# A change to a kernel

A Trainium2 kernel in raw Bass. Each change is traced through the code before it is run; then its result is given, and at the end why.

## The inputs

From the reference program:

~~~python
kernel_name = 'mk_gnn_preln_d4_gnn_r8_bb0fb2'
~~~

The reference program's inputs, by name, type and shape:

~~~text
x: float32 [6250, 128]
src: int32 [100000]
dst: int32 [100000]
edge_attr_128: float32 [100000, 128]
L0_gnn_W: float32 [128, 128]
L0_gnn_att_src: float32 [128]
L0_gnn_att_dst: float32 [128]
L0_gnn_bias: float32 [128]
L1_gnn_Wq: float32 [4, 128, 128]
L1_gnn_Wk: float32 [4, 128, 128]
L1_gnn_gamma: float32 [512]
L1_gnn_beta: float32 [512]
L1_gnn_Wr: float32 [512, 128]
L1_gnn_br: float32 [512]
L1_gnn_Wo: float32 [128, 512]
L1_gnn_bo: float32 [128]
L2_gnn_W_node: float32 [128, 128]
L2_gnn_b_node: float32 [128]
L2_gnn_W_e1: float32 [128, 128]
L2_gnn_b_e1: float32 [128]
L2_gnn_W_e2: float32 [128, 128]
L2_gnn_b_e2: float32 [128]
L2_gnn_W_fc1: float32 [128, 128]
L2_gnn_b_fc1: float32 [128]
L2_gnn_W_fc2: float32 [128, 128]
L2_gnn_b_fc2: float32 [128]
L3_gnn_W1: float32 [128, 256]
L3_gnn_b1: float32 [256]
L3_gnn_W2: float32 [256, 128]
L3_gnn_b2: float32 [128]
~~~

## The kernel

This version passes the check below. Parts that the changes do not touch are left out, as marked.

~~~python
from contextlib import ExitStack
import numpy as np
import concourse.bass as bass
from concourse import mybir
P = 128
C = 8
RING = 4
RING0 = 24
OVER_HT = 6
# ... lines 10 to 16 stand in the diff
CW = 128
G4 = 4
GN = G4 * P
# ... lines 20 to 29 left out
I32 = mybir.dt.int32
ALU = mybir.AluOpType
ACT = mybir.ActivationFunctionType
AX = mybir.AxisListType
ENG = mybir.EngineType
ds = bass.ds
def padded(n_nodes, n_edges):
    nodes = -(-(n_nodes + CW) // GN) * GN
# ... lines 38 to 45 left out
class Chain:
    def __init__(self, eng, sem, before=0):
        self.eng, self.sem, self.before, self.n = eng, sem, before, 0
    def add(self, ins):
        ins.then_inc(self.sem, 1)
        self.n += 1
        return ins
    def wait(self):
        self.eng.wait_ge(self.sem, self.before + self.n)
    def step(self, ins):
        self.add(ins)
        self.wait()
    def close(self, count):
        self.wait()
# ... lines 60 to 70 left out
def make_constants(pool, m, chain, ready):
    ch = Chain(pool, chain)
# ... lines 73 to 75 left out
    ch.step(pool.affine_select(out=m.ident[:], in_=m.ident[:], compare_op=ALU.not_equal, fill=1.0,
                               base=0, pattern=[[-1, P]], channel_multiplier=1))
# ... lines 78 to 80 left out
def setup_phase(nc, k, m, early):
    T, NP, N = k.T, k.NP, k.N
    with ExitStack() as ctx:
        sb = lambda n, s, d: ctx.enter_context(nc.sbuf_tensor(n, s, d))
        sem = lambda n: new_semaphore(nc, m, n)
# ... lines 86 to 169 left out
    return next(n for n, (first, last) in enumerate(slabs(k)) if first <= g < last)
def load_x(sp, k, m, x_from, x_loaded):
    for n, (first, last) in enumerate(slabs(k)):
        cols = slice(first * G4, last * G4)
        sp.dma_start(m.x[:, cols, :], x_from.rearrange("(n p) d -> p n d", p=P)[:, cols, :]).then_inc(x_loaded[n], 16)
def keep_x(sp, k, m, x_to, n, x_kept):
    first, last = slabs(k)[n]
    cols = slice(first * G4, last * G4)
    sp.dma_start(x_to.rearrange("(n p) d -> p n d", p=P)[:, cols, :], m.x[:, cols, :]).then_inc(x_kept, 16)
def add_bias(pool, k, m, bias, x_loaded, biased):
    for n, (first, last) in enumerate(slabs(k)):
# ... lines 181 to 188 left out
def norm_phase(nc, k, m, name, table=None, x_from=None, x_kept=None, early=None, measured=True, product=None):
    NB, NG = k.NB, k.NG
# ... lines 191 to 194 left out
        sb = lambda n, s, d=F32: ctx.enter_context(nc.sbuf_tensor(name + n, s, d))
        sem = lambda n: new_semaphore(nc, m, name + n)
        ps = lambda n: ctx.enter_context(nc.psum_tensor(name + n, [P, 512], F32))
# ... lines 198 to 339 left out
    NG, NB = k.NG, k.NB
    with ExitStack() as ctx:
        sb = lambda n, s, d: ctx.enter_context(nc.sbuf_tensor("at_" + n, s, d))
        sem = lambda n: new_semaphore(nc, m, "at_" + n)
        ps = lambda n: ctx.enter_context(nc.psum_tensor("at_" + n, [P, 512], F32))
# ... lines 345 to 409 left out
    NB, T = k.NB, k.T
    L = 2 * C
    PER = 512 // C
    with ExitStack() as ctx:
        sb = lambda n, s, d: ctx.enter_context(nc.sbuf_tensor("lu_" + n, s, d))
        sem = lambda n: new_semaphore(nc, m, "lu_" + n)
        place = [sb(f"place{r}", [P, L * P], BF16) for r in range(4)]
# ... lines 417 to 422 left out
        block_ps, away_ps = [[ctx.enter_context(nc.psum_tensor(f"lu_{n}{b}", [P, L, PER], F32)) for b in range(2)] for n in ("ps", "away")]
# ... lines 424 to 505 left out
def segment_max_phase(nc, k, m, s_el, early):
    T = k.T
    TB, TAIL = T // P, T % P
    with ExitStack() as ctx:
        sb = lambda n, s, d: ctx.enter_context(nc.sbuf_tensor("sg_" + n, s, d))
        sem = lambda n: new_semaphore(nc, m, "sg_" + n)
# ... lines 512 to 519 left out
        rows = [sb(f"rows{n}", [P, TB + 1, P], F32) for n in range(3)]
# ... lines 521 to 606 left out
        self.chunk = turn * ring + self.r
# ... lines 608 to 612 left out
def steps(eng, k, w, count, body, ring=RING):
# ... lines 614 to 623 left out
def skewed(eng, count, place, slots, period=4):
# ... lines 625 to 637 left out
def woven(eng, count, place, slots_of, period, before=None):
# ... lines 639 to 657 left out
def over_chunks(eng, k, wide, body, ring=RING):
# ... lines 659 to 663 left out
def over_chunks_lagged(eng, k, wide, first, second, per_window=None, ring=RING):
# ... lines 665 to 673 left out
    else:
# ... lines 675 to 682 stand in the diff
        path(True)
def bases_of(eng, nc, k, table, chunk, w, most=None):
    if w is not None:
        return [w * CW] * C
    _, values = nc.values_load_multi_w_load_instructions(
        table[0:1, ds(chunk * C, C)], engines=(eng.engine,), min_val=0, max_val=k.N - 1 if most is None else most,
        skip_runtime_bounds_check_because="setup_phase bounds the bases, and takes this path only where the others fit")
    return values
# ... lines 691 to 699 left out
def wait_rows(eng, landed, uses):
    for part in landed:
        eng.wait_ge(part, uses * (16 * C // len(landed)))
# ... lines 703 to 710 left out
def gather_paced(pool, rows, idx, landed, table, turn, seen, ahead=None):
# ... lines 712 to 743 left out
    early.rows, early.begun = rows, begun
# ... lines 745 to 804 left out
def gather_by_window(pool, k, m, s, table):
    if s.early is not None:
        for landed in s.early.gathered:
            wait_rows(pool, landed, 1)
            pool.sem_inc(s.idx_seen, 1)
    def chunk_rows(at):
        idx = m.idx[0][:, at.r * C:(at.r + 1) * C]
        pool.wait_ge(s.rows_free[at.r], at.turn + 1)
        pool.sem_inc(s.idx_seen, 1)
        pool.tensor_copy(idx, m.src_idx[:, ds(at.chunk * C, C)]).then_inc(s.idx_ready, 1)
        pool.wait_ge(s.idx_ready, at.n + 1)
        pool.sem_inc(s.idx_seen, 1)
        gather_chunk(pool, m.rows[at.r], idx, s.gathered_w[at.r], table)
    over_chunks(pool, k, True, chunk_rows)
def gather_in_order(pool, k, m, s, table):
    first = 0 if s.early is None else 1
# ... lines 821 to 869 left out
    def one_turn(turn, b, count, following, first=False):
# ... lines 871 to 895 left out
    sb = lambda n, s, d: ctx.enter_context(nc.sbuf_tensor(name + n, s, d))
    sem = lambda n: new_semaphore(nc, m, name + n)
    s = Names()
    s.early = early
    s.rows = m.rows if onehot_width == CW else early.rows
# ... lines 901 to 909 left out
def onehot_view(s, wide, b):
    W = CW if wide else W_NARROW
    if wide and s.onehot_wide is not None:
        return s.onehot_wide[b].rearrange("p (t w) -> p t w", w=W)
    at = s.onehot[b] if len(s.onehot) == 2 else s.onehot[0]
    first = b * C * W if len(s.onehot) == 1 and not wide else 0
    return at[:, first:first + C * W].rearrange("p (t w) -> p t w", w=W)
def onehot_of(v, m, s, chunk, w, b):
    W = W_NARROW if w is None else CW
    view = onehot_view(s, w is not None, b)
    nodes = (m.iota_f if w is None else m.iota_w)[:, 0:W]
# ... lines 921 to 926 left out
def attention_edges(nc, k, m, acc, ad, early):
    STEPS = C + 7
    with ExitStack() as ctx:
        s, sb, sem = edge_resources(nc, m, ctx, "e0_", early=early, onehot_width=W_NARROW)
# ... lines 931 to 943 left out
        with nc.Block() as block:
# ... lines 945 to 960 left out
            def _(v):
# ... lines 962 to 966 left out
                def path(wide):
                    W = CW if wide else W_NARROW
# ... lines 969 to 995 left out
                    def add(at):
                        cols = ds(chunk_window(v, k, m, at), CW)
                        v.wait_ge(s.agg_ready, at.n + 1)
                        for n, (window, part) in enumerate(((acc[:, 0, cols], slice(0, P)), (acc[0:HALF, 1, cols], slice(0, HALF)),
                                                            (acc[HALF:P, 1, cols], slice(HALF, P)))):
                            v.tensor_tensor(window, window, agg[at.b][part, n * CW:(n + 1) * CW], ALU.add).then_inc(s.added, 1)
                        v.wait_ge(s.added, 3 * at.n + 3)
                        v.sem_inc(s.agg_free, 1)
                        v.sem_inc(s.rows_free[at.r], 1)
# ... lines 1005 to 1007 left out
            def _(pe):
                def path(wide):
                    W = CW if wide else W_NARROW
                    weights = weights_of[wide]
                    def sums(at):
# ... lines 1013 to 1026 left out
def reset_windows(v, m, chain):
    v.tensor_copy(m.iota_w[:], m.iota_f[:]).then_inc(chain, 1)
# ... lines 1029 to 1031 left out
        self.n, self.b, self.half, self.static = number, number % 2 if static else None, half, static
def rounds_of(k):
    count = k.NC // ROUND
    return count, k.NC - count * ROUND
def over_rounds(eng, k, body):
    count, rest = rounds_of(k)
# ... lines 1038 to 1041 left out
    with eng.Fori(0, loops) as i:
        for b in range(2):
            at = Round(i * 2 + 2 + b, i + 1, False)
            at.b = b
# ... lines 1046 to 1061 stand in the diff
        ps = lambda n, s: ctx.enter_context(nc.psum_tensor(name + n, s, F32))
        s = Names()
        acc = m.hT
        s.early, s.onehot_wide = None, None
# ... lines 1066 to 1103 stand in the diff
                def gather_round(at):
                    for j in range(GATHER):
# ... lines 1106 to 1109 left out
                        if at.static and at.n < 2:
                            first = (at.n * ROUND + j) * C
                            gather_paced(pool, slots[r], m.src_idx[:, first:first + C], s.gathered[r], table, at.half, s.idx_seen, ahead)
                        else:
# ... lines 1114 to 1122 stand in the diff
                        for j in range(GATHER):
                            wait_rows(pool, s.gathered[GATHER * b + j], at.half + at.b)
                            pool.sem_inc(s.idx_seen, 1)
                    pool.tensor_copy(idx[b][:, 0:count * C], m.src_idx[:, ds((at.n + 1) * (ROUND * C), count * C)]).then_inc(s.idx_ready, 1)
                def narrow():
                    def body(at):
                        gather_round(at)
                        if not (at.static and at.n == 0):
                            last = at.static and at.n == rounds - 1
# ... lines 1132 to 1134 left out
                    pool.wait_ge(s.idx_ready, rounds - 1)
                    pool.sem_inc(s.idx_seen, 1)
                    for j in range(rest):
                        r = GATHER * b + j
                        pool.wait_ge(s.rows_free[r], half + 1)
# ... lines 1140 to 1157 stand in the diff
                            act.wait_ge(part_left, 12)
                        if not (at.static and at.n < 2):
                            act.wait_ge(products, at.n - 1)
# ... lines 1161 to 1172 stand in the diff
                    v.sem_inc(free, 1)
                v.sem_inc(s.agg_free, 2)
# ... lines 1175 to 1182 stand in the diff
                    def add(at):
                        window = acc[:, ds(chunk_window(v, k, m, at), CW)]
                        v.wait_ge(s.agg_ready, at.n + 1)
                        v.tensor_tensor(window, window, agg[at.b][:, 0:CW], ALU.add).then_inc(s.added, 1)
# ... lines 1187 to 1215 stand in the diff
                                        m.iota_f[:, 0:W_NARROW].unsqueeze(1).to_broadcast([P, C, W_NARROW]),
                                        m.place_f[:, ds(chunk * C, C)].unsqueeze(2).to_broadcast([P, C, W_NARROW]),
                                        ALU.is_equal).then_inc(placed_ready, 1)
                    def add(n, b, parity, j):
                        g = n * GATHER + j
                        base = v.value_load(m.base_i[0:1, ds((n * ROUND + j) * C, 1)], min_val=0, max_val=k.N - 1)
                        window = acc[:, ds(base, CW)]
                        v.wait_ge(s.agg_ready, g + 1)
                        v.tensor_tensor(window, window, agg[parity][:, 0:CW], ALU.add).then_inc(s.added, 1)
                        v.wait_ge(s.added, g + 1)
# ... lines 1226 to 1239 stand in the diff
                        third = at.static and n < 2
# ... lines 1241 to 1262 stand in the diff
                    for half in range(2):
                        windows_of(rounds - 2, b, half)
                    for j in range(rest):
                        make(rounds, (b + j) % 2, j)
# ... lines 1267 to 1274 stand in the diff
                    def sums(at):
                        rel = tile_windows(pe, nc, k, m, at)
                        pe.wait_ge(s.agg_free, at.n + 1)
                        clear_bank(pe, m, agg[at.b], CW)
                        wait_rows(pe, arrived(s, at), at.turn + 1)
                        pe.wait_ge(onehot_ready, at.n + 1)
                        for t in range(C):
                            ins = pe.matmul(agg[at.b][:, ds(rel[t], CW)], s.rows[at.r][:, t, :],
                                            s.onehot[at.b][:, t * CW:(t + 1) * CW], start=False, stop=(t == C - 1))
                        ins.then_inc(s.agg_ready, 1)
                    over_chunks(pe, k, True, sums)
                def narrow():
                    def sums(n, half, b, j):
                        g, parity, r = n * GATHER + j, (b + j) % 2, GATHER * b + j
                        rel = bases_of(pe, nc, k, m.rel_i, n * ROUND + j, None, CW - W_NARROW)
                        pe.wait_ge(s.agg_free, g + 1)
                        clear_bank(pe, m, agg[parity], CW)
                        wait_rows(pe, s.gathered[r], half + 1)
                        pe.wait_ge(placed_ready, g + 1)
                        for t in range(C):
                            ins = pe.matmul(agg[parity][:, ds(rel[t], W_NARROW)], slots[r][:, t, :],
# ... lines 1296 to 1318 stand in the diff
                        if at.static and n == 1:
                            pe.wait_ge(part_ready, 12)
                        for t in range(L):
                            build(at, t)
                            if t == 0 and not start_up:
                                sums(n - 1, at.half - 1 + b, 1 - b, 2)
                            if t == 1 and not start_up:
# ... lines 1326 to 1335 stand in the diff
                    begin(rounds - 1, 1 - b)
# ... lines 1337 to 1343 stand in the diff
    with ExitStack() as ctx:
        s, sb, sem = edge_resources(nc, m, ctx, "e2_")
        more = [sb(f"rows{r}", [P, C, P], F32) for r in range(RING2 - RING)]
        s.rows = m.rows + [rows[:] for rows in more]
# ... lines 1348 to 1370 left out
            sem(n) for n in ("product_ready", "product_taken", "added_x", "norm_chain", "h_ready", "h_stored"))
# ... lines 1372 to 1377 stand in the diff
        low1_chain, low2_chain, shift_ready, moved_ready = (sem(n) for n in ("low1_chain", "low2_chain", "shift_ready", "moved_ready"))
        filt1_ready, soft_ready, message_ready, onehot_ready = (sem(n) for n in ("filt1_ready", "soft_ready", "message_ready", "onehot_ready"))
        def walk(eng, slots_of, per_window=None, ring=RING):
# ... lines 1381 to 1384 left out
        def weave(eng, slots_of, before=None):
# ... lines 1386 to 1389 left out
        with nc.Block() as block:
            @block.sync
            def _(sp):
# ... lines 1393 to 1398 stand in the diff
                def load_nodes():
                    for t, d in ((wf1, k.dram["Wf1T"]), (wf2, k.dram["Wf2T"]), (bf1, k.dram["b_fc1"].unsqueeze(1)), (bf2, k.dram["b_fc2"].partition_broadcast(P))):
# ... lines 1401 to 1404 left out
                def narrow():
                    for n in range(RING):
                        load(At(k, None, 0, n))
                    load_nodes()
                    first, rest = RING, (k.NC - RING) // RING
                    with sp.Fori(1, 1 + rest) as i:
                        for j in range(RING):
                            load(At(k, None, i, j))
                    for n in range(first + rest * RING, k.NC):
                        load(At(k, None, 0, n))
                def wide_path():
                    over_chunks(sp, k, True, load)
                    load_nodes()
# ... lines 1418 to 1428 left out
            def _(pe):
# ... lines 1430 to 1434 left out
                def path(wide):
                    W = CW if wide else W_NARROW
# ... lines 1437 to 1453 left out
                    def sums(at):
                        rel = tile_windows(pe, nc, k, m, at)
                        pe.wait_ge(s.agg_free, at.n + 1)
                        clear_bank(pe, m, agg[at.b], CW)
                        pe.wait_ge(onehot_ready, at.n + 1)
                        for t in range(C):
                            if t % G4 == 0:
                                pe.wait_ge(message_ready, 2 * at.n + t // G4 + 1)
                            ins = pe.matmul(agg[at.b][:, ds(rel[t], W)], message[at.b][:, t * P:(t + 1) * P],
                                            s.onehot[at.b][:, t * W:(t + 1) * W], start=False, stop=(t == C - 1))
                        ins.then_inc(s.agg_ready, 1)
# ... lines 1465 to 1511 left out
            def _(act):
# ... lines 1513 to 1563 left out
                def path(wide):
# ... lines 1565 to 1576 left out
            def _(v):
# ... lines 1578 to 1583 left out
                v.tensor_scalar(shift1[:], b1[:].to_broadcast([P, 3]), -LOG2, None, ALU.add).then_inc(shift_ready, 1)
# ... lines 1585 to 1589 left out
                for n in range(3):
                    ch.step(v.tensor_copy(b2_part[:], b2[:]))
                    ch.add(v.scalar_tensor_tensor(b2_sum[:], b2_part[:], m.ident[0:3, n:n + 1], b2_sum[:], ALU.mult, ALU.add))
                    ch.step(v.tensor_tensor(b2[:], b2[:], b2_part[:], ALU.subtract))
                ch.step(v.tensor_copy(b2_parts[:], b2_sum[:].unsqueeze(1).to_broadcast([3, G4, P])))
# ... lines 1595 to 1600 stand in the diff
                        v.scalar_tensor_tensor(filt1[at.b][:], z1[:], neg_b1[:], low1[at.b][:], ALU.max, ALU.add).then_inc(filt1_ready, 1)
# ... lines 1602 to 1618 left out
                    def make(at):
                        onehot_of(v, m, s, at.chunk, at.w, at.b)[1].then_inc(onehot_ready, 1)
                    def add(at):
                        window = acc[:, ds(chunk_window(v, k, m, at), CW)]
                        v.wait_ge(s.agg_ready, at.n + 1)
                        v.tensor_tensor(window, window, agg[at.b][:, 0:CW], ALU.add).then_inc(s.added, 1)
                        v.wait_ge(s.added, at.n + 1)
                        v.sem_inc(s.agg_free, 1)
                    def x_of(g):
                        return m.x[:, ds(g * G4, G4), :]
                    def node_bias(g, bank=0):
                        v.tensor_tensor(x_of(g), x_of(g), bf2[:].unsqueeze(1).to_broadcast([P, G4, P]), ALU.add).then_inc(biased, 1)
# ... lines 1631 to 1697 left out
def softmax_edges(nc, k, m, acc, shift_row, top, den, early):
    SHIFTS, LOGITS_N = 10, 6
    with ExitStack() as ctx:
        s, sb, sem = edge_resources(nc, m, ctx, "e1_", onehots=1, early=early)
        s.rows = m.rows + [m.hT[:, n * C * P:(n + 1) * C * P].rearrange("p (t d) -> p t d", d=P) for n in range(RING1 - RING)]
        s.idx = [sb(f"idx{b}", [P, RING1 * C], I32) for b in range(2)]
        ps = lambda n: ctx.enter_context(nc.psum_tensor("e1_" + n, [P, 512], F32))
        key = [sb(f"key{b}", [P, HEADS, CW], F32) for b in range(2)]
# ... lines 1706 to 1727 left out
        def shape(wide):
            W = CW if wide else W_NARROW
            return W, 512 // (HEADS * W), C * HEADS * W // 512
        def walk(eng, begin, work, finish, ring=RING):
# ... lines 1732 to 1808 left out
                    def sums(at, rel):
                        to = agg[at.b][:].rearrange("p (h w) -> p h w", w=CW)
                        for g in range(per):
                            pe.wait_ge(weights_ready, at.n * per + g + 1)
                            part = weights[(at.b * per + g) % 2]
                            for q in range(G):
                                t = g * G + q
                                ins = pe.matmul(to[:, :, ds(rel[t], W)], s.rows[at.r][:, t, :],
                                                part[:, q * HEADS * W:(q + 1) * HEADS * W], start=False, stop=(t == C - 1))
                            if g < per - 1:
                                ins.then_inc(weights_read, 1)
                        ins.then_inc(s.agg_ready, 1)
# ... lines 1821 to 1920 left out
                    def add(at):
                        base = chunk_window(v, k, m, at)
                        window, faded = acc[:, :, ds(base, CW)], acc[:, :, ds(base, W)]
                        v.tensor_tensor(faded, faded, over(fade[at.b][:], [P, HEADS, W]), ALU.mult).then_inc(s.added, 1)
                        v.wait_ge(s.agg_ready, at.n + 1 + RING)
                        v.sem_inc(weights_read, 1)
                        v.wait_ge(s.added, 2 * at.n + 1)
                        v.tensor_tensor(window, window, agg[at.b][:].rearrange("p (h w) -> p h w", w=CW), ALU.add).then_inc(s.added, 1)
                        v.wait_ge(s.added, 2 * at.n + 2)
                        v.sem_inc(s.agg_free, 1)
# ... lines 1931 to 1957 left out
    def sb(self, n, shape, dt=F32):
        return self.ctx.enter_context(self.nc.sbuf_tensor(self.name + n, shape, dt))
    def ps(self, n):
        return self.ctx.enter_context(self.nc.psum_tensor(self.name + n, [P, 512], F32))
    def sem(self, n):
        return new_semaphore(self.nc, self.m, self.name + n)
# ... lines 1964 to 1968 left out
    NB, NG = k.NB, k.NG
# ... lines 1970 to 1974 left out
        lines, cols = a.sb("lines", [NB, LINES, P]), a.sb("cols", [P, LINES, NB])
        e, top, whole, share = a.sb("e", [P, 2, NB]), a.sb("top", [P, NB]), a.sb("whole", [P, NB]), a.sb("share", [P, 2, NB])
# ... lines 1977 to 2456 left out
def build(nc, k):
    k.NC, k.NB, k.NG, k.NW = k.T // C, k.NP // P, k.NP // GN, k.NP // CW
    m = Names()
    m.semaphores = []
    def sbuf(ctx, name, shape, dt=F32):
        return ctx.enter_context(nc.sbuf_tensor("m_" + name, shape, dt))
    def nodes(ctx, layer):
        m.x = sbuf(ctx, f"x_{layer}", [P, k.NB, P])
    with ExitStack() as whole:
        m.src_idx = sbuf(whole, "src_idx", [P, k.T], I32)
        m.place_f = sbuf(whole, "place_f", [P, k.T])
        m.base_i = sbuf(whole, "base_i", [1, k.T], I32)
        m.rel_i = sbuf(whole, "rel_i", [1, k.T], I32)
        m.narrow_i = sbuf(whole, "narrow_i", [1, 1], I32)
        m.iota_f = sbuf(whole, "iota_f", [P, P])
# ... lines 2472 to 2477 left out
        m.rows = [sbuf(whole, f"rows{b}", [P, C, P]) for b in range(RING)]
# ... lines 2479 to 2481 left out
        with ExitStack() as layer:
# ... lines 2483 to 2507 left out
            acc = sbuf(layer, "acc0", [P, 2, k.NP])
# ... lines 2509 to 2514 left out
        with ExitStack() as layer:
            acc = sbuf(layer, "acc1", [P, HEADS, k.NP])
# ... lines 2517 to 2522 left out
            with ExitStack() as ctx:
# ... lines 2524 to 2528 left out
                norm_phase(nc, k, m, "n2_", x_kept=x_kept,
# ... lines 2530 to 2535 stand in the diff
        perceptron_output(nc, k, m, k.dram["out"])
        clear_semaphores(nc, m)
def kernel(**inputs):
# ... lines 2539 to 2541 left out
    N, E = a["x"].shape[0], a["src"].shape[0]
    NP, T = padded(N, E)
# ... lines 2544 to 2571 left out
        "b2": a["L3_gnn_b2"],
    }
# ... lines 2574 to 2580 stand in the diff
    scratch = {"x_dram": ((NP, P), F32), "line_dram": ((3, NP), F32), "key_dram": ((P, HEADS, NP), F32), "as_dram": ((NP,), F32),
               "el_dram": ((3, EP), F32), "lo_dram": ((EP,), BF16), "hi_dram": ((EP,), BF16), "hT_dram": ((P, NP), F32)}
    for name, (shape, dt) in scratch.items():
        k.dram[name] = nc.dram_tensor(name, shape, dt).ap()
    k.table = [nc.dram_tensor(f"table{n}", (NP, P), F32).ap() for n in range(4)]
# ... lines 2586 to 2588 left out
~~~

## The check

Each version is built for the chip and then run in the instruction-level simulator with its race detector on. The run must end, and the outputs must be finite and agree with the reference within bounds. A version can fail by a data race, a semaphore race, a deadlock, NaN or inf, wrong values, a read of memory that it has not written, or a refusal by the build. The simulator fills memory that was never written with NaN and refuses most reads of bytes that still belong to an earlier tile.

## Change 1, to the kernel above

~~~diff
--- before.py
+++ after.py
@@ -10,7 +10,10 @@
 SHARED = 8
 RING1 = 10
 RING2 = 8
-ROUND, GATHERED = 5, 3
+ROUND, GATHERED = 6, 3
+SHARE = 4
+SHARE_COLS = 39
+SHARE_FIRST, SHARE_WIDTH = (0, 5, 12, 18), (12, 18, 18, 21)
 PER_GROUP = 8
 IN_SETUP, IN_TABLES, IN_MAXIMA = 14, 30, 20
 W_NARROW = 16
@@ -675,8 +678,8 @@
         with eng.Fori(0, k.NW) as w:
             run(w, RING)
             per_window(w)
-def both_paths(eng, m, path):
-    narrow = eng.value_load(m.narrow_i[:], min_val=0, max_val=1)
+def both_paths(eng, m, path, flag=None):
+    narrow = eng.value_load((m.narrow_i if flag is None else flag)[:], min_val=0, max_val=1)
     with eng.If(narrow != 0):
         path(False)
     with eng.Else():
@@ -1046,16 +1049,58 @@
             body(at)
     for n in range(2 + 2 * loops, count):
         body(Round(n, n // 2, True))
+def plan_counts(v, k, m, planned, tile_first, tile_last, plan, fit):
+    T = rounds_of(k)[0] * ROUND * C
+    assert T * P <= k.E
+    ch = Chain(v, planned)
+    of_share = lambda t: t[:, 0:T].rearrange("p (g i) -> p g i", i=SHARE)
+    first, last = plan[0][:], plan[1][:]
+    ch.add(v.tensor_copy(first, tile_first[:]))
+    ch.step(v.tensor_copy(last, tile_last[:]))
+    begins = of_share(first)[:, :, 0:1].to_broadcast([P, T // SHARE, SHARE])
+    ch.step(v.tensor_tensor(of_share(last), of_share(last), begins, ALU.subtract))
+    at = tile_first[:].bitcast(F32)
+    ch.step(v.tensor_tensor(of_share(at), of_share(first), begins, ALU.subtract))
+    for i in range(SHARE):
+        part = of_share(last)[:, :, i]
+        ch.add(v.tensor_scalar(part, part, float(1 - SHARE_FIRST[i] - SHARE_WIDTH[i]), None, ALU.add))
+        part = of_share(at)[:, :, i]
+        ch.add(v.tensor_scalar(part, part, -float(SHARE_FIRST[i]), None, ALU.add))
+    ch.wait()
+    ch.add(v.tensor_reduce(fit[:, 0:1], last[:, 0:T], AX.X, ALU.max))
+    ch.step(v.tensor_reduce(fit[:, 1:2], at[:, 0:T], AX.X, ALU.min))
+    ch.add(v.tensor_scalar(fit[:, 0:1], fit[:, 0:1], 0.0, None, ALU.is_le))
+    ch.step(v.tensor_scalar(fit[:, 1:2], fit[:, 1:2], 0.0, None, ALU.is_ge))
+    ch.add(v.tensor_copy(fit[0:1, 3:4], m.narrow_i[:]))
+    ch.step(v.tensor_tensor(fit[:, 2:3], fit[:, 0:1], fit[:, 1:2], ALU.mult))
+    ch.step(v.tensor_tensor(fit[0:1, 2:3], fit[0:1, 2:3], fit[0:1, 3:4], ALU.mult))
+    ch.add(v.tensor_copy(m.fits_i[:], fit[0:1, 2:3]))
+    whole_no, valid = tile_last[:], plan[1][:]
+    ch.step(v.tensor_scalar(whole_no, m.src_idx[:], P - 1, None, ALU.bitwise_and))
+    ch.step(v.tensor_copy(m.low[:], whole_no))
+    ch.step(v.tensor_scalar(whole_no, m.src_idx[:], 7, None, ALU.logical_shift_right))
+    ch.step(v.tensor_copy(m.key[:], whole_no))
+    for i in range(SHARE):
+        part = of_share(m.key[:])[:, :, i]
+        ch.add(v.scalar_tensor_tensor(part, part, float(SHARE_WIDTH[i]), of_share(at)[:, :, i], ALU.mult, ALU.add))
+    ch.add(v.tensor_scalar(valid, m.place_f[:], float(W_NARROW), None, ALU.is_lt))
+    ch.step(v.tensor_tensor(m.key[:, 0:T], m.key[:, 0:T], m.place_f[:, 0:T], ALU.add))
+    ch.step(v.scalar_tensor_tensor(m.key[:], m.key[:], 1.0, valid, ALU.add, ALU.mult))
+    ch.step(v.tensor_scalar(m.key[:], m.key[:], -1.0, None, ALU.add))
 def mixed_sum_edges(nc, k, m, name, table):
     NB, NC = k.NB, k.NC
-    COLS = NB * W_NARROW
-    PART = COLS // 2
-    L = 2 * C
-    HOTS = 4
     GATHER = GATHERED
+    L = (ROUND - GATHER) * C
+    SHARES = L // SHARE
+    SUMS = SHARES * SHARE_COLS
+    COLS = NB * max(SHARE_WIDTH)
+    HOTS = 2 * SHARE
+    banks = [NB * n // SHARE for n in range(SHARE + 1)]
     rounds, rest = rounds_of(k)
-    slab = [NB * n // 4 for n in range(5)]
+    CUT = 44
+    slab = [0, 15, 30, CUT, NB]
     shares = [NB * 3 * n // (L - 1) for n in range(L)]
+    assert max(banks[n + 1] - banks[n] for n in range(SHARE)) * SHARE_COLS <= 512 and CUT * 2 * P <= NB * SUMS
     with ExitStack() as ctx:
         sb = lambda n, s, d: ctx.enter_context(nc.sbuf_tensor(name + n, s, d))
         sem = lambda n: new_semaphore(nc, m, name + n)
@@ -1066,38 +1111,38 @@
         more = [sb(f"rows{n}", [P, C, P], F32) for n in range(2 * GATHER - RING)]
         s.rows = m.rows
         slots = m.rows + more
-        counts = [sb(f"counts{b}", [P, NB, L * W_NARROW], BF16) for b in range(2)]
+        counts = [sb(f"counts{b}", [P, NB, SUMS], BF16) for b in range(2)]
         nodes = sb("nodes", [P, 3, NB, P], BF16)
-        whole = counts[1][:].rearrange("p n w -> p (n w)").bitcast(F32).rearrange("p (n d) -> p n d", d=P)
-        low, key = sb("low", [P, k.T], F32), sb("key", [P, k.T], F32)
-        whole_no = counts[0][:].rearrange("p n w -> p (n w)").bitcast(I32)[:, 0:k.T]
-        valid = counts[0][:].rearrange("p n w -> p (n w)").bitcast(F32)[:, k.T:2 * k.T]
+        whole_head = counts[1][:].rearrange("p n w -> p (n w)")[:, 0:CUT * 2 * P].bitcast(F32).rearrange("p (n d) -> p n d", d=P)
+        whole_tail = sb("whole_tail", [P, NB - CUT, P], F32)
+        whole = lambda q: whole_head[:, slab[q]:slab[q + 1], :] if q < 3 else whole_tail[:]
         number = sb("number", [P, COLS], F16)
-        number_i = counts[1][:].rearrange("p n w -> p (n w)").bitcast(I32)[:, 0:COLS]
+        number_i = counts[0][:].rearrange("p n w -> p (n w)").bitcast(I32)[:, 0:COLS]
         number_b = sb("number_b", [P, P], BF16)
         low_hot = [sb(f"low_hot{n}", [P, P], BF16) for n in range(HOTS)]
-        key_hot = [sb(f"key_hot{n}", [P, COLS], BF16) for n in range(HOTS)]
+        key_hot = [sb(f"key_hot{n}", [P, NB * SHARE_WIDTH[n % SHARE]], BF16) for n in range(HOTS)]
         place_hot = [sb(f"place_hot{n}", [P, C * W_NARROW], F32) for n in range(2)]
         s.onehot = [counts[b][:].rearrange("p n w -> p (n w)").bitcast(F32)[:, 0:C * CW] for b in range(2)]
         idx = [sb(f"idx{b}", [P, GATHER * C], I32) for b in range(2)]
         agg = [ps(f"agg{n}", [P, 512]) for n in range(2)]
         out_ps = [ps(f"out{n}", [P, 512]) for n in range(2)]
-        count_ps = [ps(f"count{n}", [P, 2, 512]) for n in range(2)]
+        count_ps = [ps(f"count{n}", [P, 512]) for n in range(SHARE)]
         s.rows_free = [sem(f"rows_free{b}") for b in range(len(slots))]
         s.gathered = [[sem(f"gathered{b}_{q}") for q in range(PARTS)] for b in range(len(slots))]
         s.gathered_w = s.gathered
         s.idx_ready, s.idx_seen = sem("idx_ready"), sem("idx_seen")
         s.agg_ready, s.agg_free, s.added = sem("agg_ready"), sem("agg_free"), sem("added")
         onehot_ready, start, windows = sem("onehot_ready"), sem("start"), sem("windows")
-        number_ready, whole_loaded, keys = sem("number_ready"), sem("whole_loaded"), sem("keys")
+        number_ready, whole_loaded, number_kept = sem("number_ready"), sem("whole_loaded"), sem("number_kept")
         hot_ready, counted, count_free, products = sem("hot_ready"), sem("counted"), sem("count_free"), sem("products")
         placed_ready, window_added, part_ready, part_left = sem("placed_ready"), sem("window_added"), sem("part_ready"), sem("part_left")
         with nc.Block() as block:
             @block.sync
             def _(sp):
-                sp.wait_ge(number_ready, 2)
-                sp.dma_start(whole, table.rearrange("(n p) d -> p n d", p=P)).then_inc(whole_loaded, 16)
-                sp.wait_ge(whole_loaded, 16)
+                blocks = table.rearrange("(n p) d -> p n d", p=P)
+                sp.dma_start(whole_head, blocks[:, 0:CUT, :]).then_inc(whole_loaded, 16)
+                sp.dma_start(whole_tail[:], blocks[:, CUT:NB, :]).then_inc(whole_loaded, 16)
+                sp.wait_ge(whole_loaded, 32)
             @block.gpsimd
             def _(pool):
                 pool.iota(number_i, [[1, COLS]], base=0, channel_multiplier=0).then_inc(number_ready, 1)
@@ -1114,9 +1159,9 @@
                             if j == 0:
                                 pool.wait_ge(s.idx_ready, at.n - 1)
                                 pool.sem_inc(s.idx_seen, 1)
-                            steps_of = ((10, 12, 13), (16, 17, 18), (21, 23, 24))[j]
+                            steps_of = ((12, 14, 16), (20, 22, 24), (28, 30, 32))[j]
                             gather_behind(pool, slots[r], idx[at.b][:, j * C:(j + 1) * C], s.gathered[r], table, s.idx_seen,
-                                          [(counted, at.n * L + (t + 3 - 2 * L)) for t in steps_of])
+                                          [(counted, at.n * L + (t + 1 + SHARE - 2 * L)) for t in steps_of])
                 def copy_next(at, count):
                     b = 1 - at.b
                     if not (at.static and at.n < 3):
@@ -1140,18 +1185,18 @@
                         pool.sem_inc(s.idx_seen, 1)
                         gather_paced(pool, slots[r], idx[b][:, j * C:(j + 1) * C], s.gathered[r], table, half, s.idx_seen,
                                      s.gathered[r - 1] if j else None)
-                both_paths(pool, m, lambda wide: gather_by_window(pool, k, m, s, table) if wide else narrow())
+                both_paths(pool, m, lambda wide: gather_by_window(pool, k, m, s, table) if wide else narrow(), m.fits_i)
             @block.scalar
             def _(act):
                 def narrow():
-                    act.wait_ge(whole_loaded, 16)
+                    act.wait_ge(whole_loaded, 32)
                     def split(n):
                         part, q = n // 4, n % 4
                         if part:
                             act.wait_ge(part_left, n - 3)
                         rows = slice(slab[q], slab[q + 1])
                         act.activation(nodes[:, part, rows, :].rearrange("p n d -> p (n d)"),
-                                       whole[:, rows, :].rearrange("p n d -> p (n d)"), ACT.Copy).then_inc(part_ready, 1)
+                                       whole(q).rearrange("p n d -> p (n d)"), ACT.Copy).then_inc(part_ready, 1)
                     def body(at):
                         first = at.static and at.n == 0
                         if at.static and at.n == 1:
@@ -1161,12 +1206,14 @@
                         for t in range(L):
                             if first and t < 12:
                                 split(t)
-                            act.wait_ge(counted, at.n * L + t + 3)
-                            act.activation(counts[at.b][:, :, t * W_NARROW:(t + 1) * W_NARROW].rearrange("p (h n) w -> p h n w", h=2),
-                                           count_ps[t % 2][:, :, 0:PART].rearrange("p h (n w) -> p h n w", w=W_NARROW),
-                                           ACT.Copy).then_inc(count_free, 1)
+                            share, bank = t // SHARE, t % SHARE
+                            blocks = slice(banks[bank], banks[bank + 1])
+                            act.wait_ge(counted, at.n * L + (t + 1 + SHARE))
+                            act.activation(counts[at.b][:, blocks, share * SHARE_COLS:(share + 1) * SHARE_COLS],
+                                           count_ps[bank][:, 0:(banks[bank + 1] - banks[bank]) * SHARE_COLS].rearrange(
+                                               "p (n w) -> p n w", w=SHARE_COLS), ACT.Copy).then_inc(count_free, 1)
                     over_rounds(act, k, body)
-                both_paths(act, m, lambda wide: None if wide else narrow())
+                both_paths(act, m, lambda wide: None if wide else narrow(), m.fits_i)
             @block.vector
             def _(v):
                 for free in s.rows_free:
@@ -1175,8 +1222,9 @@
                 reset_windows(v, m, start)
                 v.wait_ge(number_ready, 1)
                 v.tensor_copy(number[:], number_i).then_inc(number_ready, 1)
-                v.tensor_copy(number_b[:], m.iota_f[:]).then_inc(keys, 1)
+                v.tensor_copy(number_b[:], m.iota_f[:]).then_inc(number_kept, 1)
                 v.wait_ge(number_ready, 2)
+                v.wait_ge(number_kept, 1)
                 def wide_path():
                     def make(at):
                         onehot_of(v, m, s, at.chunk, at.w, at.b)[1].then_inc(onehot_ready, 1)
@@ -1187,29 +1235,22 @@
                         v.wait_ge(s.added, at.n + 1)
                         v.sem_inc(s.agg_free, 1)
                         v.sem_inc(s.rows_free[at.r], 1)
-                    v.wait_ge(whole_loaded, 16)
+                    v.wait_ge(whole_loaded, 32)
                     over_chunks_lagged(v, k, True, make, add, lambda w: next_window(v, m, windows, w))
                 def narrow():
-                    ch = Chain(v, keys, 1)
-                    ch.step(v.tensor_scalar(whole_no, m.src_idx[:], P - 1, None, ALU.bitwise_and))
-                    ch.step(v.tensor_copy(low[:], whole_no))
-                    ch.step(v.tensor_scalar(whole_no, m.src_idx[:], 7, None, ALU.logical_shift_right))
-                    ch.step(v.tensor_copy(key[:], whole_no))
-                    ch.step(v.scalar_tensor_tensor(key[:], key[:], float(W_NARROW), m.place_f[:], ALU.mult, ALU.add))
-                    ch.step(v.tensor_scalar(valid, m.place_f[:], float(W_NARROW), None, ALU.is_lt))
-                    ch.step(v.scalar_tensor_tensor(key[:], key[:], 1.0, valid, ALU.add, ALU.mult))
-                    ch.step(v.tensor_scalar(key[:], key[:], -1.0, None, ALU.add))
                     def leave(n):
                         part, q = n // 4, n % 4
                         v.wait_ge(part_ready, n + 1)
                         rows = slice(slab[q], slab[q + 1])
-                        v.tensor_tensor(whole[:, rows, :], whole[:, rows, :], nodes[:, part, rows, :], ALU.subtract).then_inc(part_left, 1)
+                        v.tensor_tensor(whole(q), whole(q), nodes[:, part, rows, :], ALU.subtract).then_inc(part_left, 1)
                     def hots(at, t):
                         tile = at.n * (ROUND * C) + GATHER * C + t
-                        v.wait_ge(counted, 1 if at.static and at.n * L + t < HOTS - 2 else at.n * L + t + 3 - HOTS)
+                        if t % SHARE == 0 and not (at.static and at.n == 0 and t == 0):
+                            v.wait_ge(counted, at.n * L + t)
                         q = t % HOTS
-                        v.tensor_scalar(low_hot[q][:], number_b[:], low[:, ds(tile, 1)], None, ALU.is_equal).then_inc(hot_ready, 1)
-                        v.tensor_scalar(key_hot[q][:], number[:], key[:, ds(tile, 1)], None, ALU.is_equal).then_inc(hot_ready, 1)
+                        v.tensor_scalar(low_hot[q][:], number_b[:], m.low[:, ds(tile, 1)], None, ALU.is_equal).then_inc(hot_ready, 1)
+                        v.tensor_scalar(key_hot[q][:], number[:, 0:NB * SHARE_WIDTH[q % SHARE]], m.key[:, ds(tile, 1)], None,
+                                        ALU.is_equal).then_inc(hot_ready, 1)
                     def make(n, b, j):
                         chunk = n * ROUND + j
                         v.tensor_tensor(place_hot[b][:].rearrange("p (t w) -> p t w", w=W_NARROW),
@@ -1226,14 +1267,12 @@
                         v.sem_inc(s.agg_free, 1)
                         v.sem_inc(s.rows_free[GATHER * b + j], 1)
                     def windows_of(n, b, half):
-                        chunk = n * ROUND + GATHER + half
                         v.wait_ge(products, n + 1)
-                        for t, base in enumerate(bases_of(v, nc, k, m.base_i, chunk, None)):
-                            window = acc[:, ds(base, W_NARROW)]
-                            count = n * L + half * C + t
-                            cols = slice((half * C + t) * W_NARROW, (half * C + t + 1) * W_NARROW)
-                            v.wait_ge(window_added, count + L + L)
-                            v.tensor_tensor(window, window, out_ps[b][:, cols], ALU.add).then_inc(window_added, 1)
+                        for i in range(half * SHARES // 2, (half + 1) * SHARES // 2):
+                            base = v.value_load(m.base_i[0:1, ds((n * ROUND + GATHER) * C + i * SHARE, 1)], min_val=0, max_val=k.N - 1)
+                            window = acc[:, ds(base, SHARE_COLS)]
+                            v.wait_ge(window_added, n * SHARES + (i + 2 * SHARES))
+                            v.tensor_tensor(window, window, out_ps[b][:, i * SHARE_COLS:(i + 1) * SHARE_COLS], ALU.add).then_inc(window_added, 1)
                     def body(at):
                         n, b = at.n, at.b
                         second = at.static and n == 0
@@ -1241,22 +1280,22 @@
                         for t in range(L):
                             if t == 1:
                                 make(n, b, 0)
-                            if t == 4 and not second:
+                            if t == 7 and not second:
                                 add(n - 1, 1 - b, 1 - b, 2)
-                            if t in (5, 12) and not third:
-                                windows_of(n - 2, b, 0 if t == 5 else 1)
-                            if t == 6:
+                            if t in (9, 18) and not third:
+                                windows_of(n - 2, b, 0 if t == 9 else 1)
+                            if t == 10:
                                 make(n, 1 - b, 1)
-                            if t == 9:
+                            if t == 15:
                                 add(n, b, b, 0)
-                            if t == 11:
+                            if t == 17:
                                 make(n, b, 2)
-                            if t == 14:
+                            if t == 23:
                                 add(n, b, 1 - b, 1)
                             hots(at, t)
                             if second and 2 <= t < 14:
                                 leave(t - 2)
-                    v.sem_inc(window_added, 2 * L)
+                    v.sem_inc(window_added, 2 * SHARES)
                     over_rounds(v, k, body)
                     b = rounds % 2
                     add(rounds - 1, 1 - b, 1 - b, 2)
@@ -1267,8 +1306,8 @@
                         add(rounds, b, (b + j) % 2, j)
                     for half in range(2):
                         windows_of(rounds - 1, 1 - b, half)
-                    v.wait_ge(window_added, (rounds + 2) * L)
-                both_paths(v, m, lambda wide: wide_path() if wide else narrow())
+                    v.wait_ge(window_added, (rounds + 2) * SHARES)
+                both_paths(v, m, lambda wide: wide_path() if wide else narrow(), m.fits_i)
             @block.tensor
             def _(pe):
                 def wide_path():
@@ -1296,23 +1335,28 @@
                                             place_hot[parity][:, t * W_NARROW:(t + 1) * W_NARROW], start=False, stop=(t == C - 1))
                         ins.then_inc(s.agg_ready, 1)
                     def build(at, t):
-                        q, count = t % HOTS, at.n * L + t
-                        pe.wait_ge(hot_ready, 2 * count + 2)
-                        pe.wait_ge(count_free, count + 1)
-                        for half in range(2):
-                            ins = pe.matmul(count_ps[t % 2][:, half, 0:PART], low_hot[q][:], key_hot[q][:, half * PART:(half + 1) * PART],
-                                            start=True, stop=True)
+                        share, bank = t // SHARE, t % SHARE
+                        first, last = banks[bank], banks[bank + 1]
+                        if bank == 0:
+                            pe.wait_ge(hot_ready, 2 * (at.n * L + (t + SHARE)))
+                        pe.wait_ge(count_free, at.n * L + (t + 1))
+                        place = count_ps[bank][:, 0:(last - first) * SHARE_COLS].rearrange("p (n w) -> p n w", w=SHARE_COLS)
+                        for i in range(SHARE):
+                            q, width = share * SHARE % HOTS + i, SHARE_WIDTH[i]
+                            ins = pe.matmul(place[:, :, SHARE_FIRST[i]:SHARE_FIRST[i] + width], low_hot[q][:],
+                                            key_hot[q][:, first * width:last * width].rearrange("p (n w) -> p n w", w=width),
+                                            start=(i == 0), stop=(i == SHARE - 1))
                         ins.then_inc(counted, 1)
                     def multiply(n, b, first, last):
                         for i in range(first, last):
                             part, block_no = i // NB, i % NB
-                            ins = pe.matmul(out_ps[b][:, 0:L * W_NARROW], nodes[:, part, block_no, :], counts[b][:, block_no, :],
+                            ins = pe.matmul(out_ps[b][:, 0:SUMS], nodes[:, part, block_no, :], counts[b][:, block_no, :],
                                             start=(i == 0), stop=(i == 3 * NB - 1))
                         if last == 3 * NB:
                             ins.then_inc(products, 1)
                     def begin(n, b):
-                        pe.wait_ge(count_free, (n + 1) * L + 2)
-                        pe.wait_ge(window_added, n * L + L)
+                        pe.wait_ge(count_free, n * L + (L + SHARE))
+                        pe.wait_ge(window_added, n * SHARES + SHARES)
                     def body(at):
                         n, b = at.n, at.b
                         start_up = at.static and n == 0
@@ -1326,10 +1370,10 @@
                                 begin(n - 1, 1 - b)
                             if t >= 1 and not start_up:
                                 multiply(n - 1, 1 - b, shares[t - 1], shares[t])
-                            if t in (5, 10):
-                                sums(n, at.half, b, 0 if t == 5 else 1)
-                    pe.sem_inc(counted, 2)
-                    pe.sem_inc(count_free, 2)
+                            if t in (8, 16):
+                                sums(n, at.half, b, 0 if t == 8 else 1)
+                    pe.sem_inc(counted, SHARE)
+                    pe.sem_inc(count_free, SHARE)
                     over_rounds(pe, k, body)
                     b, half = rounds % 2, rounds // 2
                     sums(rounds - 1, (rounds - 1) // 2, 1 - b, 2)
@@ -1337,7 +1381,7 @@
                     multiply(rounds - 1, 1 - b, 0, 3 * NB)
                     for j in range(rest):
                         sums(rounds, half, b, j)
-                both_paths(pe, m, lambda wide: wide_path() if wide else narrow())
+                both_paths(pe, m, lambda wide: wide_path() if wide else narrow(), m.fits_i)
 def filter_edges(nc, k, m, acc, table):
     E = C * P
     SETUP = 15
@@ -1372,6 +1416,10 @@
         NORM = G4 + 7
         log_ready, rstd_ready, node_shift_ready = sem("log_ready"), sem("rstd_ready"), sem("node_shift_ready")
         consts, start, windows = sem("consts"), sem("start"), sem("windows")
+        tiles_loaded, planned = sem("tiles_loaded"), sem("planned")
+        tile_first, tile_last = sb("tile_first", [P, k.T], I32), sb("tile_last", [P, k.T], I32)
+        plan = [sb(f"plan{n}", [P, k.T], F32) for n in range(2)]
+        fit = sb("fit", [P, 4], F32)
         edge_ready = [sem(f"edge_ready{b}") for b in range(2)]
         z1_ready, z2_ready, z1_free, z2_free = sem("z1_ready"), sem("z2_ready"), sem("z1_free"), sem("z2_free")
         low1_ready, low2_ready, low1_free, low2_free = (sem(n) for n in ("low1_ready", "low2_ready", "low1_free", "low2_free"))
@@ -1393,6 +1441,8 @@
                 for t, d in ((w1, k.dram["We1T"]), (w2, k.dram["We2T"]), (b1, k.dram["b_e1"].unsqueeze(1)),
                              (b2, k.dram["b_e2"].partition_broadcast(3))):
                     sp.dma_start(t[:], d).then_inc(consts, 16)
+                sp.dma_start(tile_first[:], k.dram["dst_first"].partition_broadcast(P)).then_inc(tiles_loaded, 16)
+                sp.dma_start(tile_last[:], k.dram["dst_last"].partition_broadcast(P)).then_inc(tiles_loaded, 16)
                 def load(at):
                     sp.wait_ge(z1_ready, at.n + 1)
                     sp.dma_start(edge[at.b][:], k.dram["edge_T"][:, ds(at.chunk * E, E)]).then_inc(edge_ready[at.b], 16)
@@ -1595,6 +1645,8 @@
                 ch.close(SETUP - 1)
                 for free, count in ((s.agg_free, 2), (z1_free, 1), (z2_free, 2), (low1_free, 2), (low2_free, 2)):
                     v.sem_inc(free, count)
+                v.wait_ge(tiles_loaded, 32)
+                plan_counts(v, k, m, planned, tile_first, tile_last, plan, fit)
                 def path(wide):
                     def first_filter(at):
                         v.wait_ge(low1_ready, at.n + 1)
@@ -2530,6 +2582,8 @@
                            product=(k.dram["WnT"], k.dram["b_node"], k.table[2]))
         clear_semaphores(nc, m)
         nodes(whole, 3)
+        m.low, m.key = sbuf(whole, "low", [P, k.T]), sbuf(whole, "key", [P, k.T])
+        m.fits_i = sbuf(whole, "fits_i", [1, 1], I32)
         filter_edges(nc, k, m, m.hT, k.table[3])
         clear_semaphores(nc, m)
         mixed_sum_edges(nc, k, m, "e3_", k.table[3])
@@ -2574,7 +2628,7 @@
     arrays = {name: np.ascontiguousarray(value) for name, value in arrays.items()}
     nc = bacc.Bacc("TRN2", target_bir_lowering=False, num_devices=1)
     k = Names()
-    k.N, k.NP, k.T = N, NP, T
+    k.N, k.NP, k.T, k.E = N, NP, T, E
     k.dram = {name: nc.dram_tensor(name, value.shape, mybir.dt.from_np(value.dtype), kind="ExternalInput").ap()
               for name, value in arrays.items()}
     k.dram["out"] = nc.dram_tensor("out", (NP, P), F32, kind="ExternalOutput").ap()
~~~

### Trace

1. Hunks in order.
 - Constants: ROUND 5→6, and new SHARE=4, SHARE_COLS=39, SHARE_FIRST and SHARE_WIDTH.
 - `both_paths` takes a flag.
 - New `plan_counts` works on tile_first, tile_last, plan, fit, `m.low`, `m.key`, `m.fits_i`, with semaphore `planned`.
 - `mixed_sum_edges`: four one-bank `count_ps`, HOTS=8, counts [P,NB,SUMS], `whole` cut into head and tail, number_i moved to counts[0], `keys` replaced by `number_kept`.
 - sync: two loads on `whole_loaded`, and the number wait is gone.
 - pool: pacing counts.
 - scalar: evacuation by bank.
 - vector: old key chain removed, hots by share, `windows_of` by share.
 - tensor: four matmuls per bank.
 - `filter_edges`: new buffers, two DMAs and the `plan_counts` call.
 - `build`: low, key and fits_i live in `whole`. `kernel`: `k.E`.

2. Sizes. L=(6-3)*8=24, SHARES=6, SUMS=6*39=234. The asserts need at most 13 blocks a bank (13*39=507) and 44*256=11264 <= 234*NB, so NB is 49 to 52. NB is a multiple of 4, so the design fits NB=52. Banks become 0,13,26,39,52. PSUM: agg 2, out 2, count 4, eight banks in all. Output is 234 fp32, within a bank.

3. SBUF. counts shrink from 26624 to 24336 B each. key_hot grows to 2*69*52*2=14352 B from 6656. low and key move out, and filter_edges gains 4T words plus low and key. T and the other allocations are left out, so no total can be formed.

4. Does dropping `sp.wait_ge(number_ready, 2)` expose number_i? It now sits in counts[0], while the head load writes counts[1] (44*512=22528 B of 24336). The first ACT write to counts[0] waits on `counted`, whose builds wait on `hot_ready`, issued after V passed `number_ready` 2. Disjoint and ordered. Both loads share a semaphore, but every reader waits for the full 32.

5. Are the 39 columns of a bank all written? The ranges are 0-11, 5-22, 12-29, 18-38. Matmul i=0 has start=True and clears the bank's bits; by the Trainium skill's PSUM page a later matmul without it adds where a bit is set and overwrites where clear. Overlap columns add and the others are set. Moving width is at most 13*21=273. By that page's rule this is sound on the chip.

6. Hot slots. PE adds 4 to `counted`. At n=0, t=8, V waits `counted >= 8`, meaning builds 0..3 are complete; they were the readers of slots 0..3 from share 0. At t=4 the wait is 4, met at once, with fresh slots 4..7. At n=1, t=0 the wait is 24, so builds to 19 are done, the readers of slots 0..3. PE's build at bank 0 waits for hot_ready 2*(t+4), supplied by hots t..t+3. No overwrite and no cycle.

7. Deadlock with splits? V's `leave(n)` follows `hots(n+2)`. ACT split(n) follows evacuation n-1, which needs build n-1 and hots to the end of its share, at most n+2. For n=1 that is hots 3, already issued. V's add at t=15 needs sums at PE t=8 (hots to 11); the add at t=23 needs PE t=16 (hots to 19). In the middle, begin(n-1) wants window_added 6n; the seed 12 plus six for each of rounds 0..n-3 gives exactly 6n. The last wait is (rounds+2)*6. All close.

8. counts[1] in round 1: ACT still waits `part_left` 12, so the whole_head bytes are finished with. number in F16 goes to 51*21+20=1091, exact below 2048.

9. `plan_counts`, opening part. Copies of first and last: `add`, `step`, so wait 2. The two subtracts are stepped, 3 and 4. Eight adds on separate columns follow, then `ch.wait()` at 12. The two reduces end in a step at 14. The is_le and is_ge pair ends in a step at 16, the copy of narrow_i and the product at 18, the second product at 19. Each reader follows a wait. tile_last and plan[1] are reused only after their readers were waited for.

10. `plan_counts`, key part. `ch.add(fits_i)` is 20; the bitwise_and step is 21, low copy 22, shift 23, key copy 24, each waited. Then:
 `for i in range(SHARE): ... ch.add(v.scalar_tensor_tensor(part, part, float(SHARE_WIDTH[i]), of_share(at)[:, :, i], ...))`
 gives 25, 26, 27, 28, writing strided columns of `m.key`, with no wait. `ch.add(v.tensor_scalar(valid, ...))` is 29, no wait. Then
 `ch.step(v.tensor_tensor(m.key[:, 0:T], m.key[:, 0:T], m.place_f[:, 0:T], ALU.add))` is number 30.
 `step` is `self.add(ins)` and then `self.wait()`, so its wait for 30 comes after this instruction has been issued. The last wait V passed before it was 24.

11. Is this read of `m.key` ordered behind writes 25..28 some other way? All are on VectorE. The Trainium skill's Vector engine page says the drain does not make a same-engine read-after-write safe, and that a semaphore is what orders it. It also reports that one intervening DVE op hid the staleness in measurement. Write 28 has only `valid` between it and the read, but that is a timing observation and no ordering edge. No other engine signals `planned`. Instruction 30 also rewrites those bytes, so both read and write are unordered with 25..28.

12. Could the wait exist elsewhere? The earlier loop in the same function ends with `ch.wait()`, and this one does not. The removed chain stepped each key operation. Printed read-after-writes, such as acc windows behind `v.wait_ge(s.added, ...)`, carry a wait.

13. Remaining: instruction 31 follows the wait for 30, so `valid` (29) and key are covered there; 32 likewise. fits_i, low and key are read in the next phase. dst_first, dst_last, their dtype and their equality with base_i are in left-out lines.

14. Weighing. The round pipeline closes. The unordered access of `m.key` between the share loop and the `tensor_tensor` runs on every execution of filter_edges, before the mixed phase starts. The simulated values may well come out right, but the race detector should report it first. The remaining doubt lies in space, the hidden inputs, and whether the detector orders same-engine instructions.

Verdict before the run: it fails with a data race (chance of passing: 9 in 100).

### Result

The version failed with a data race.

~~~text
RaceCondition: Single-core race (core 0)
READ(m_key) without proper synchronization with prior op WRITE(m_key) which is DVE instruction #4796, but this READ is only synchronized with DVE instructions through #4795.
Prior Instruction I-27897 : DVE TensorScalarPtr wait:S[e2_planned]>=24 out=[dt.float32@m_key_set:[[784, 128], [4, 192]]] in=[dt.float32@m_key_set:[[784, 128], [4, 192]], 12, dt.float32@e2_tile_first_set:[[784, 128], [4, 192]]] op0=AluOpType.mult reverse0=False op1=AluOpType.add reverse1=False apply_transpose=False is_tensor_scalar_addr=False is_scalar_tensor_tensor=True is_tensor_tensor_scan=False negate_second_output=False  update:S[e2_planned]++1
Current Instruction I-27902 : DVE TensorTensor out=[dt.float32@m_key_set:[[784, 128], [1, 768]]] in=[dt.float32@m_key_set:[[784, 128], [1, 768]], dt.float32@m_place_f_set:[[784, 128], [1, 768]]] op=AluOpType.add  update:S[e2_planned]++1
~~~

## Why change 1 failed

Another version passed the same check. Against the failing version (the hunks that bear on the fault; 6 others are left out):

~~~diff
--- before.py
+++ after.py
@@ -1083,12 +1083,12 @@
     for i in range(SHARE):
         part = of_share(m.key[:])[:, :, i]
         ch.add(v.scalar_tensor_tensor(part, part, float(SHARE_WIDTH[i]), of_share(at)[:, :, i], ALU.mult, ALU.add))
-    ch.add(v.tensor_scalar(valid, m.place_f[:], float(W_NARROW), None, ALU.is_lt))
+    ch.step(v.tensor_scalar(valid, m.place_f[:], float(W_NARROW), None, ALU.is_lt))
     ch.step(v.tensor_tensor(m.key[:, 0:T], m.key[:, 0:T], m.place_f[:, 0:T], ALU.add))
     ch.step(v.scalar_tensor_tensor(m.key[:], m.key[:], 1.0, valid, ALU.add, ALU.mult))
     ch.step(v.tensor_scalar(m.key[:], m.key[:], -1.0, None, ALU.add))
 def mixed_sum_edges(nc, k, m, name, table):
-    NB, NC = k.NB, k.NC
+    NB = -(-k.N // P)
     GATHER = GATHERED
     L = (ROUND - GATHER) * C
     SHARES = L // SHARE
~~~

In `plan_counts` the loop `ch.add(v.scalar_tensor_tensor(part, part, float(SHARE_WIDTH[i]), of_share(at)[:, :, i], ALU.mult, ALU.add))` writes four strided column sets of `m.key` as `planned` increments 25 to 28. `valid` is 29, also a plain `ch.add`. The `tensor_tensor` over `m.key[:, 0:T]` is 30, and its `ch.step` waits only after it is issued. The last wait before it was for 24.

The message fits. I-27897 carries `S[e2_planned]>=24` and writes 192 columns at step 4, so it is the i=0 share. I-27902 comes five later, carries no wait and reads 768 columns. DVE instruction #4796 is unwaited; only those through #4795 are covered.

The repair makes the `valid` line `ch.step(...)`, so the engine waits for 29 first, which covers all four share writes. That orders the pair and so cures it.

The rule is in the message and on the Vector engine skill page: same-engine program order does not make a read-after-write safe. The page adds that one intervening DVE op removed the staleness in its measurements. `valid` lies between the last share write and the read, so wrong data on a chip is unproven. No chip run is shown.

The trace in hindsight. Steps 10 and 11 decided it: writes 25 to 28, `valid` 29, read 30, last wait 24. The reported write is the first of the four, I-27897, which step 11's range includes. The recount gives the same chain values 2, 3, 4, 12, 14, 16, 18, 19 and 24, and NB=52. The result settles two doubts: the version builds, so space was enough, and the detector does not take same-engine DVE instructions as ordered by program order alone. The race stopped the run in `filter_edges`, so steps 4 to 8 on the mixed phase were not run in this version. Steps 3 and 13 left T and the `dst_first` data open because those lines are left out; the message now prints a `m_key` row of 784 elements, of which the racing read takes 768.

To carry over. When a helper both increments and then waits, check that some wait falls after the last write of a run of plain `add` calls and before the first instruction that reads those bytes. A `step` on the reader itself comes too late, even when all of them run on the Vector engine.
